# A change to a kernel

A Trainium2 kernel in raw Bass. Each change is traced through the code before it is run; then its result is given, and at the end why.

## The inputs

From the reference program:

~~~python
kernel_name = 'mk_adaln_d1_jaxref_r8_1d7159'
~~~

The reference program's inputs, by name, type and shape:

~~~text
L0_attn_x: float32 [16, 256, 128]
L0_attn_Wq: float32 [128, 128]
L0_attn_Wk: float32 [128, 128]
L0_attn_Wv: float32 [128, 128]
L0_attn_Wo: float32 [128, 128]
L0_ffn_Wqkv: float32 [6, 128, 3072]
L0_ffn_q_scale: float32 [6, 64]
L0_ffn_k_scale: float32 [6, 64]
L0_ffn_Wo: float32 [6, 1024, 128]
L0_ffn_ln_g: float32 [6, 128]
L0_ffn_ln_b: float32 [6, 128]
L0_ffn_W1: float32 [6, 128, 682]
L0_ffn_b1: float32 [6, 682]
L0_ffn_W2: float32 [6, 341, 128]
L0_ffn_b2: float32 [6, 128]
L0_c: float32 [16, 128]
L0_wmod: float32 [128, 768]
~~~

## The kernel

This version passes the check below. Parts that the changes do not touch are left out, as marked.

~~~python
from contextlib import ExitStack
import numpy as np
import concourse.bass as bass
from concourse import mybir
F32 = mybir.dt.float32
BF16 = mybir.dt.bfloat16
ACT = mybir.ActivationFunctionType
ALU = mybir.AluOpType
AX = mybir.AxisListType
P = 128
D = 128
B, S = 16, 256
TPB = S // P
NT = B * TPB
DEPTH = 6
H, DH = 16, 64
INNER = H * DH
PAIRS = H // 2
WIN = 32
WINS = P // WIN
BAND = 2 * WIN
F = 341
FCH = [(0, 128), (128, 128), (256, 85)]
HPC = 8
CH = HPC * DH
KQ = 4
AHEAD = 3
# ... lines 28 to 34 stand in the diff
ATT1_SCALE = float(D) ** -0.5
CR = 4
CHUNK_COL = [0, INNER, CH, INNER + CH]
def build(nc, a_x, a_wq, a_wk, a_wv, a_wo, f_wqkv, f_qs, f_ks, f_wo, f_g, f_b, f_w1, f_b1, f_w2, f_b2,
          c_in, wmod, ident_in, masks_in, center_in, rope_in, out):
    with ExitStack() as ctx:
        def sb(name, shape, dt=F32):
            return ctx.enter_context(nc.sbuf_tensor(name, shape, dt))
        def sem(name):
            return ctx.enter_context(nc.semaphore(name))
        def ps(name, n):
            return ctx.enter_context(nc.psum_tensor(name, [P, n, 512], F32))
        gp, tp, sp_, po, zp = ps("gp", 2), ps("tp", 1), ps("simp", 2), ps("po", 2), ps("zp", 1)
        bank = [gp[:, 0], gp[:, 1], tp[:, 0], sp_[:, 0], sp_[:, 1], po[:, 0], po[:, 1], zp[:, 0]]
        ident = sb("ident", [P, P])
        identb = sb("identb", [P, P], BF16)
        mask_f = sb("mask_f", [P, 2 * BAND + P])
        masks = sb("masks", [P, 2 * BAND + P], BF16)
        mask_first, mask_band, mask_causal = masks[:, 0:BAND], masks[:, BAND:2 * BAND], masks[:, 2 * BAND:]
        center = sb("center", [P, P])
        rope = sb("rope", [P, 4, TPB, DH])
# ... lines 56 to 59 left out
        x1 = sb("x1", [P, NT, D])
        gb = sb("gb", [P, B, D])
        w1q, w1k, w1v, w1o = (sb(f"w1{n}", [P, D]) for n in "qkvo")
        wmod_s = sb("wmod_s", [P, 6 * D])
        crow = sb("crow", [B, D])
        cT = sb("cT", [P, B])
        csig = sb("csig", [P, B])
        cden = sb("cden", [P, B])
        cinv = sb("cinv", [P, B])
        csilu = sb("csilu", [P, B])
        cb_l = sb("cb_l", [P, P])
        mod = sb("mod", [P, 6, D])
        gate_sign = sb("gate_sign", [P, 2, D])
# ... lines 73 to 84 left out
        p1T = sb("p1T", [P, 3 * P])
        wqkv = sb("wqkv", [P, 3 * INNER])
# ... lines 87 to 103 stand in the diff
        sq = sb("sq", [P, KQ, CH])
        prod = sb("prod", [P, 2, 2 * CH])
        rsum = sb("rsum", [P, KQ, CH])
        n2 = sb("n2", [P, KQ * HPC])
        n2g = sb("n2g", [P, KQ * HPC])
# ... lines 109 to 115 left out
        vw = sb("vw", [P, 2, WINS, CH])
# ... lines 117 to 122 left out
        xf = sb("xf", [P, TPB, D])
        xb = sb("xb", [P, TPB, D])
# ... lines 125 to 129 left out
        ha = sb("ha", [P, TPB, F])
        hg = sb("hg", [P, TPB, F])
# ... lines 132 to 137 stand in the diff
                size = int(np.prod(shape))
                view = flat[:, at:at + size]
                at += size
                yield view.rearrange("p (a b) -> p a b", b=shape[1]) if len(shape) == 2 else view
        mod_b, gate_sign_b, gate_pos_b, gate_abs_b, p1_b, cb_l_b = lend(v[:], (6, D), (2, D), (2, D), (2, D), (P + S,), (P,))
        mod, gate_sign, gate_pos, gate_abs, p1, cb_l = ([mod[:], mod_b], [gate_sign[:], gate_sign_b], [gate_pos[:], gate_pos_b], [gate_abs[:], gate_abs_b], [p1[:], p1_b], [cb_l[:], cb_l_b])
# ... lines 144 to 149 left out
        v1_a, o1T_a, att1_a, ga_a = lend(oT[:], (TPB, D), (S,), (TPB, D), (D,))
        v1_b, o1T_b, att1_b, ga_b = lend(sq[:], (TPB, D), (S,), (TPB, D), (D,))
# ... lines 152 to 158 stand in the diff
        x_full = sem("x_full")
        xs_begun = sem("xs_begun")
        tables_done = sem("tables_done")
        xs_ready, xT_done, yT_ready = (sem(n) for n in ("xs_ready", "xT_done", "yT_ready"))
        chunk_done, sq_done, prod_done, red_done = (sem(n) for n in ("chunk_done", "sq_done", "prod_done", "red_done"))
        guard_done, ln_done, y0_done, na_done, nb_done, rn_done = (
            sem(n) for n in ("guard_done", "ln_done", "y0_done", "na_done", "nb_done", "rn_done"))
        rsum_done, rot_done, turned, t_copied, v_done = (sem(n) for n in ("rsum_done", "rot_done", "turned", "t_copied", "v_done"))
        sims_begun, pv_begun, vw_free = sem("sims_begun"), sem("pv_begun"), sem("vw_free")
        vw_in = [sem(f"vw_in{u}") for u in range(2)]
        sims_done, max_done, sub_done, exp_done, sum_done, inv_done, norm_done = (
# ... lines 170 to 183 stand in the diff
            return slice(i, i + 1) if isinstance(i, int) else bass.ds(i, 1)
        def stream(eng, frame):
            def layer_frames(L):
                for f in range(AHEAD):
                    frame(L * B + f, f, L)
# ... lines 189 to 199 left out
        def edge(f, L, at):
            return isinstance(f, int) and f == at and not (isinstance(L, int) and L == DEPTH)
        def tile_at(f, back, s):
            return (f - back) % B * TPB + s if isinstance(f, int) else (f - back) * TPB + s
        block = ctx.enter_context(nc.Block())
        @block.sync
        def _(sp):
            for s in vw_in:
# ... lines 208 to 226 stand in the diff
                cols = slice(CHUNK_COL[k], CHUNK_COL[k] + CH)
                sp.dma_start(wqkv[:, cols], of(f_wqkv, L)[:, :, cols].rearrange("l p n -> p (l n)")).then_inc(wq_in[k], 16)
            def load_v(L):
                cols = slice(2 * INNER, 3 * INNER)
                sp.dma_start(wqkv[:, cols], of(f_wqkv, L)[:, :, cols].rearrange("l p n -> p (l n)")).then_inc(wv_in, 16)
            def load_wo(L):
                wo_rows = of(f_wo, L).rearrange("l (g c a d) n -> g a d (l c) n", g=2, c=4, a=2)
                for ab in range(2):
                    for g in range(2):
# ... lines 236 to 243 stand in the diff
            def bands(q, s):
                sp.wait_ge(pv_done, q * 2 + (s + CR - 1))
                sp.sem_inc(vw_free, 1)
                sp.wait_ge(v_done, q * 2 + (s + 1 + CR))
                for ab in range(2):
                    low, head = ab * DH, slice(ab * CH, (ab + 1) * CH)
                    for w in range(1, WINS):
                        sp.dma_start(vw[low:low + BAND, s, w], v[(w - 1) * WIN:(w + 1) * WIN, s, head]).then_inc(vw_in[s], 16)
                    sp.dma_start(vw[low + WIN:low + BAND, s, 0], v[0:WIN, s, head]).then_inc(vw_in[s], 16)
                    if s:
# ... lines 254 to 260 stand in the diff
                    for f in range(AHEAD):
# ... lines 262 to 274 stand in the diff
                    bands(q + 2, 0)
                    bands(q + 2, 1)
                with sp.Fori(AHEAD, B - 1) as j:
# ... lines 278 to 280 left out
            def next_qkv(L):
                for k in range(KQ):
                    sp.wait_ge(chunk_done, L * (6 * NT) + (k + 1 - 6 + CR))
                    load_qk(L, k)
                sp.wait_ge(chunk_done, L * (6 * NT) + CR)
                load_v(L)
            for k in range(KQ):
# ... lines 288 to 293 stand in the diff
                bands(L * B + (B - 1), 1)
            for i in range(4):
                part = slice(i * NT // 4, (i + 1) * NT // 4)
                sp.wait_ge(gated, i + 1)
                sp.dma_start(o_dram[:, part, :], x[:, part, :]).then_inc(out_done, 16)
            sp.wait_ge(out_done, 64)
        @block.gpsimd
        def _(pool):
            for s in (xs_ready, rsum_done, rot_done, norm_done, f_var, f_rstd, f_xb, f_hm):
                pool.sem_inc(s, CR)
            nc.gpsimd.memset(neg_half[:], -0.5).then_inc(pool_setup, 1)
            nc.gpsimd.memset(eps[:], EPS).then_inc(pool_setup, 1)
# ... lines 306 to 315 stand in the diff
                        nc.gpsimd.tensor_tensor(var1[u][:], ssq[u][:], eps[:, 0:TPB], ALU.add).then_inc(m_pool[u], 1)
                        pool.wait_ge(m_pool[u], j * GA + (2 * half + 1))
                        nc.gpsimd.tensor_tensor(rstd[u][:], var1[u][:], neg_half[:, 0:TPB], ALU.pow).then_inc(m_pool[u], 1)
            def load_x(q, s, f, back, L):
                pool.wait_ge(xT_done, q * 2 + (s + CR))
                if not (isinstance(L, int) and L == 0) or (isinstance(f, int) and f - back == B):
                    pool.wait_ge(f_fin, q * 2 + (s + 1 - NT + CR))
                pool.sem_inc(xs_begun, 1)
# ... lines 324 to 331 stand in the diff
                pool.wait_ge(prod_done, tile * KQ + (c + 1 + CR))
                pool.wait_ge(turned, tile * KQ + (c - 3 + CR))
                straight, crossed = (prod[:, c % 2, i * CH:(i + 1) * CH].rearrange("p (h x d) -> p h x d", x=2, d=DH // 2)
                                     for i in range(2))
                nc.gpsimd.tensor_tensor(rsum[:, c].rearrange("p (h x d) -> p h x d", x=2, d=DH // 2),
# ... lines 337 to 344 left out
            def normalise(q, s):
                pool.wait_ge(inv_done, q * 2 + (s + 1 + CR))
                p = pr[:, s].rearrange("p c (a k) -> p (c a) k", a=2)
                nc.gpsimd.tensor_tensor(p, p, pinv[:, :, None].to_broadcast([P, H, BAND]), ALU.mult).then_inc(norm_done, 1)
            def ffn_rstd(q):
                pool.wait_ge(f_ss, q + (1 + CR))
                nc.gpsimd.tensor_tensor(vaf[:], ssf[:], eps[:, 0:TPB], ALU.add).then_inc(f_var, 1)
# ... lines 352 to 361 stand in the diff
                pool.wait_ge(f_hT, q * 2 + (s - 1 + CR))
# ... lines 363 to 370 stand in the diff
                if new:
                    rotary_sum(q, 0, 0)
                if one:
                    normalise(q - 1, 0)
                if new:
# ... lines 376 to 379 left out
                    load_x(q + 1, 0, f, -1, L)
                    rotate(q, 0, 0)
                if two:
# ... lines 383 to 395 stand in the diff
                if two:
                    ffn_gated(q - 2, 0)
                    ffn_gated(q - 2, 1)
# ... lines 399 to 404 stand in the diff
            stream(pool, frame)
# ... lines 406 to 416 stand in the diff
                    nc.scalar.activation(mod[u][:, 3:6, :], bank[1 + 4 * u][:, 0:3 * D].rearrange("p (a d) -> p a d", d=D), ACT.Copy).then_inc(m_act[u], 1)
                for u in range(2):
# ... lines 419 to 424 stand in the diff
                for u in range(2):
                    act.wait_ge(m_pe[u], j * PA + 3)
                    nc.scalar.activation(q1T[u][:], bank[3 + 4 * u][:, 0:S], ACT.Copy).then_inc(m_act[u], 1)
                    nc.scalar.activation(k1T[u][:], bank[0 + 4 * u][:, 0:S], ACT.Copy).then_inc(m_act[u], 1)
                for u in range(2):
                    act.wait_ge(m_dve[u], j * DA + 16)
                    nc.scalar.activation(p1[u][:, 0:P], bank[2 + 4 * u][:, 0:P], ACT.Exp, scale=ATT1_SCALE, bias=nms1[u][:, 0:1],
                                         accum_out=sum1[u][:, 0:1]).then_inc(m_act[u], 1)
                    nc.scalar.activation(p1[u][:, P:P + S], bank[2 + 4 * u][:, P:P + S], ACT.Exp, scale=ATT1_SCALE, bias=nms1[u][:, 1:2],
# ... lines 434 to 449 left out
            def t_copy(q, s, c):
# ... lines 451 to 454 left out
                dst = kT[:, pairs, WIN + s * P:WIN + (s + 1) * P] if c % 2 else qT[:, pairs, :]
# ... lines 456 to 490 left out
            def ffn_squares(q):
                act.wait_ge(f_yc, q + (1 + CR))
                for i in range(TPB):
                    last = nc.scalar.activation(sqf[:, i, :], Z[:, i * P:(i + 1) * P], ACT.Square, scale=RMS_SCALE, accum_out=ssf[:, i:i + 1])
# ... lines 495 to 504 left out
            def frame(q, f, L):
# ... lines 506 to 514 left out
                if one:
                    t_copy(q - 1, 1, 0)
# ... lines 517 to 525 stand in the diff
                    square(q, 0, 3)
                if two:
# ... lines 528 to 564 left out
            nc.scalar.preload_act_table_set("natural_log_exp_and_others")
            y_copy(0, 0)
# ... lines 567 to 593 stand in the diff
                    nc.vector.tensor_scalar(nmean[u][:], tsum[u][:], -1.0 / D, None, ALU.mult).then_inc(m_dve[u], 1)
                    dve.wait_ge(m_dve[u], at + (first + 1))
# ... lines 596 to 602 stand in the diff
                    nc.vector.tensor_scalar(mod[u][:, 1::3, :], mod[u][:, 1::3, :], 1.0, None, ALU.add)
                    nc.vector.tensor_scalar(gate_pos[u][:], mod[u][:, 2::3, :], 0.25, None, ALU.max).then_inc(m_dve[u], 1)
                    nc.vector.tensor_scalar(gate_sign[u][:], mod[u][:, 2::3, :], 0.0, 2.0, ALU.is_ge, ALU.mult).then_inc(m_dve[u], 1)
                    dve.wait_ge(m_dve[u], at + 5)
                    nc.vector.scalar_tensor_tensor(out=gate_abs[u][:], in0=mod[u][:, 2::3, :], scalar=-1.0, in1=gate_pos[u][:],
                                                   op0=ALU.mult, op1=ALU.max).then_inc(m_dve[u], 1)
# ... lines 609 to 616 stand in the diff
                        nc.vector.scalar_tensor_tensor(out=h1[u][:, t, :], in0=xc[u][:, t, :], scalar=rstd[u][:, t:t + 1], in1=mod[u][:, 1, :],
                                                       op0=ALU.mult, op1=ALU.mult).then_inc(m_dve[u], 1)
                    dve.wait_ge(m_dve[u], at + 11)
                    nc.vector.tensor_tensor(h1s[u][:], h1[u][:], mod[u][:, 0:1, :].to_broadcast([P, TPB, D]), ALU.add).then_inc(m_dve[u], 1)
# ... lines 621 to 623 left out
                for u in range(2):
# ... lines 625 to 627 left out
                    dve.wait_ge(m_dve[u], at + 15)
                    nc.vector.tensor_scalar(nms1[u][:], nm1[u][:], ATT1_SCALE, None, ALU.mult).then_inc(m_dve[u], 1)
                for u in range(2):
                    dve.wait_ge(m_act[u], j * AA + 8)
                    nc.vector.reciprocal(rin1[u][:], sum1[u][:]).then_inc(m_dve[u], 1)
                    dve.wait_ge(m_dve[u], at + 17)
                    nc.vector.tensor_scalar(p1[u][:, 0:P], p1[u][:, 0:P], rin1[u][:, 0:1], None, ALU.mult).then_inc(m_dve[u], 1)
                    nc.vector.tensor_scalar(p1[u][:, P:P + S], p1[u][:, P:P + S], rin1[u][:, 1:2], None, ALU.mult).then_inc(m_dve[u], 1)
                for u in range(2):
                    dve.wait_ge(m_pe[u], j * PA + 7)
                    nc.vector.tensor_tensor(att1[u][:], bank[1 + 4 * u][:, 0:S].rearrange("p (t d) -> p t d", t=TPB),
                                            ga[u][:, None, :].to_broadcast([P, TPB, D]), ALU.mult).then_inc(m_dve[u], 1)
                    dve.wait_ge(m_dve[u], at + 20)
                    nc.vector.tensor_tensor(xn[u][:], x1[:, tiles[u], :], att1[u][:], ALU.add).then_inc(m_dve[u], 1)
                    dve.wait_ge(m_dve[u], at + 21)
                    centred(u, 22, xn[u][:])
                    nc.vector.tensor_copy(x1[:, tiles[u], :], xn[u][:])
                for u in range(2):
                    dve.wait_ge(m_pool[u], j * GA + 4)
                    for t in range(TPB):
                        nc.vector.scalar_tensor_tensor(out=h1[u][:, t, :], in0=xc[u][:, t, :], scalar=rstd[u][:, t:t + 1], in1=mod[u][:, 4, :],
# ... lines 649 to 662 stand in the diff
                nc.vector.tensor_reduce(n2[:, 2 * i * HPC:(2 * i + 2) * HPC],
                                        sq[:, 2 * i:2 * i + 2].rearrange("p c (h d) -> p (c h) d", d=DH), AX.X,
                                        ALU.add).then_inc(red_done, 1)
            def guard(q, s):
                dve.wait_ge(red_done, (q * 2 + s) * 2 + (2 + CR))
# ... lines 668 to 710 left out
            def ffn_value(q, s):
                dve.wait_ge(f_hm, q * 2 + (s - 1 + CR))
                dve.wait_ge(f_ha, q * 2 + (s + 1 + CR))
                nc.vector.scalar_tensor_tensor(out=ha[:, s], in0=G[1][:, 0:F], scalar=rsf[:, s:s + 1], in1=bias1[:, 0:F],
                                               op0=ALU.mult, op1=ALU.add).then_inc(f_hab, 1)
            def ffn_out(q, s, f, back):
                dve.wait_ge(f_xb, q + (1 + CR))
# ... lines 718 to 737 stand in the diff
                    ffn_out(q - 3, 1, f, 3)
# ... lines 739 to 762 stand in the diff
                if one:
# ... lines 764 to 774 stand in the diff
                    norms(q, 1, 0)
# ... lines 776 to 783 stand in the diff
                    maxima(q, 0)
                    shifted(q, 0)
# ... lines 786 to 793 left out
            for i in range(4):
                part = slice(i * NT // 4, (i + 1) * NT // 4)
                xo = x[:, part, :]
                dve.wait_ge(scaled, i + 1)
                nc.vector.tensor_tensor(xo, xo, x1[:, part, :], ALU.add).then_inc(gated, 1)
# ... lines 799 to 816 stand in the diff
                        last = nc.tensor.transpose(bank[2 + 4 * u][:, t * P:(t + 1) * P], h1s[u][:, t, :], ident[:])
# ... lines 818 to 823 stand in the diff
                        last = mm(bank[1 + 4 * u][:, t * D:(t + 1) * D], h1T[u][:, t * P:(t + 1) * P], w1v[:], start=True, stop=True)
                    last.then_inc(m_pe[u], 1)
                for u in range(2):
                    pe.wait_ge(m_act[u], j * AA + 6)
                    for q, k, at in ((0, 0, 0), (1, 0, 1), (1, 1, 2)):
                        o = bank[2 + 4 * u][:, at * P:(at + 1) * P]
                        if q == k:
                            mm(o, identb[:], mask_causal, start=True, stop=False)
                        last = mm(o, q1T[u][:, q * P:(q + 1) * P], k1T[u][:, k * P:(k + 1) * P], start=(q != k), stop=True)
                    last.then_inc(m_pe[u], 1)
                for u in range(2):
                    pe.wait_ge(m_dve[u], j * DA + 19)
                    for i in range(3):
                        last = nc.tensor.transpose(bank[3 + 4 * u][:, i * P:(i + 1) * P], p1[u][:, i * P:(i + 1) * P], ident[:])
                    last.then_inc(m_pe[u], 1)
# ... lines 839 to 843 left out
                for u in range(2):
                    pe.wait_ge(m_act[u], j * AA + 10)
                    for t in range(TPB):
                        last = mm(bank[1 + 4 * u][:, t * D:(t + 1) * D], o1T[u][:, t * P:(t + 1) * P], w1o[:], start=True, stop=True)
# ... lines 848 to 851 left out
            def chunk(q, s, c):
                if c < KQ:
                    last = mm(G[c % 2], yT[:, s, 0:P], wqkv[:, CHUNK_COL[c]:CHUNK_COL[c] + CH], start=True, stop=True)
                else:
                    heads = wqkv[:, 2 * INNER:3 * INNER].rearrange("p (c a d) -> p a c d", a=2, d=DH)[:, c % 2]
                    last = mm(G[c % 2].rearrange("p (c d) -> p c d", d=DH), yT[:, s, 0:P], heads, start=True, stop=True)
                last.then_inc(chunk_done, 1)
            def turn(q, s, c):
# ... lines 860 to 862 left out
                for i in range(4):
                    last = nc.tensor.transpose(T[:, i * P:(i + 1) * P], rsum[:, c, i * P:(i + 1) * P], ident[:])
# ... lines 865 to 922 left out
            def ffn_h_turn(q, s):
                pe.wait_ge(f_hm, q * 2 + (s + 1 + CR))
                for c, (at, size) in enumerate(FCH):
                    last = nc.tensor.transpose(T[0:size, c * P:(c + 1) * P], hm[:, s, at:at + size], ident[:])
                last.then_inc(f_hT, 1)
            def ffn_down(q, s):
                pe.wait_ge(f_hTc, q * 2 + (s + 1 + CR))
                for c, (at, size) in enumerate(FCH):
                    last = mm(Z[:, 0:D], hT[0:size, s, c * P:(c + 1) * P], w2[0:size, c, :], start=(c == 0), stop=(c == 2))
                last.then_inc(f_z, 1)
            def frame(q, f, L):
# ... lines 934 to 963 left out
                if new:
                    if first:
# ... lines 966 to 977 stand in the diff
                    if three:
                        pe.wait_ge(f_fin, (q - 3) * 2 + (2 + CR))
# ... lines 980 to 982 left out
                if new:
                    if first:
                        pe.wait_ge(wq_in[3], L * 16 + 16)
                    pe.wait_ge(prod_done, q * (2 * KQ) + (2 + CR))
                    chunk(q, 0, 3)
                if two:
# ... lines 989 to 1000 stand in the diff
                    if first:
                        pe.wait_ge(wv_in, L * 16 + 16)
                    pe.wait_ge(prod_done, q * (2 * KQ) + (3 + CR))
# ... lines 1004 to 1017 left out
                if two:
                    if tail == 1:
                        pe.wait_ge(f_hgb, (q - 3) * 2 + (2 + CR))
# ... lines 1021 to 1026 stand in the diff
                    turn(q, 0, 0)
                    pe.wait_ge(yT_ready, q * 2 + (2 + CR))
                    if two:
# ... lines 1030 to 1099 left out
    ident = np.eye(P, dtype=f32)
# ... lines 1101 to 1104 left out
    masks = np.concatenate([first, own, prev, own, np.where(np.arange(P)[None, :] > q, f32(MASKED), f32(0))], 1).astype(f32)
    center = (ident - f32(1.0 / D)).astype(f32)
    half = np.arange(0, DH, 2, dtype=f32)
# ... lines 1108 to 1113 left out
    scale = np.power(base[None, :], power[:, None], dtype=f32)
    scale = np.concatenate([scale, scale], -1)
# ... lines 1116 to 1118 left out
    rope = np.stack([cos * inv, sin * inv, cos * scale * f32(QK_SCALE), sin * scale * f32(QK_SCALE)], 0)
    rope = rope.reshape(4, TPB, P, DH).transpose(2, 0, 1, 3)
# ... lines 1121 to 1137 left out
~~~

## The check

Each version is built for the chip and then run in the instruction-level simulator with its race detector on. The run must end, and the outputs must be finite and agree with the reference within bounds. A version can fail by a data race, a semaphore race, a deadlock, NaN or inf, wrong values, a read of memory that it has not written, or a refusal by the build. The simulator fills memory that was never written with NaN and refuses most reads of bytes that still belong to an earlier tile.

## Change 1, to the kernel above

~~~diff
--- before.py
+++ after.py
@@ -28,7 +28,7 @@
 MASKED = -1.0e25
 EPS = 1e-5
 RMS_SCALE = float(D) ** -0.5
-POOL_SETUP = 7
+POOL_SETUP = 6
 LN_SCALE = 65536.0
 LN_BIAS = 8.0 * float(np.log(2.0))
 QK_SCALE = 8.0
@@ -87,17 +87,12 @@
         wo = sb("wo", [P, PAIRS, D])
         qsb = sb("qsb", [P, DEPTH, DH])
         ksb = sb("ksb", [P, DEPTH, DH])
-        tables = sb("tables", [P, 4, TPB, DH])
-        w1 = sb("w1", [P, 2 * F])
-        w1g = sb("w1g", [P, 2 * F])
+        tables = sb("tables", [P, 2, 4, TPB, DH])
         w1c = sb("w1c", [P, 2 * F])
         w2 = sb("w2", [P, 3, D])
         lng = sb("lng", [P, DEPTH])
         lnb = sb("lnb", [P, DEPTH])
-        lnb_l = sb("lnb_l", [P, P])
-        b1r = sb("b1r", [P, 2 * F])
         b2all = sb("b2all", [P, DEPTH, D])
-        b2r = sb("b2r", [P, D])
         bias1 = sb("bias1", [P, 2 * F])
         xs = sb("xs", [P, D])
         yT = sb("yT", [P, 2, P + 1])
@@ -132,6 +127,12 @@
         gg = sb("gg", [P, TPB, F])
         hm = sb("hm", [P, TPB, F])
         hT = sb("hT", [P, TPB, 3 * P])
+        w1c_dram = nc.dram_tensor("w1c_all", (DEPTH, P, 2 * F), F32)
+        b1c_dram = nc.dram_tensor("b1c_all", (DEPTH, 2 * F), F32)
+        w1_all = x[:].rearrange("p a b -> p (a b)")[:, 0:DEPTH * 2 * F].rearrange("p (l n) -> p l n", l=DEPTH)
+        b1_all = vw[:].rearrange("p s w n -> p (s w n)")[0:1, 0:DEPTH * 2 * F].rearrange("p (l n) -> p l n", l=DEPTH)
+        w1g = [hg[:].rearrange("p a b -> p (a b)"), gg[:].rearrange("p a b -> p (a b)")]
+        w1n = [ha[:].rearrange("p a b -> p (a b)"), hm[:].rearrange("p a b -> p (a b)")]
         def lend(buf, *shapes):
             flat, at = buf.rearrange("p a b -> p (a b)"), 0
             for shape in shapes:
@@ -152,7 +153,10 @@
         v1, o1T, att1, ga = ([v1_a, v1_b], [o1T_a, o1T_b], [att1_a, att1_b], [ga_a, ga_b])
         p1T_b, = lend(rsum[:], (3 * P,))
         p1T, = ([p1T[:], p1T_b],)
-        const_in, out_done, wv_in, wo_in, w1_in, w2_in = (sem(n) for n in ("const_in", "out_done", "wv_in", "wo_in", "w1_in", "w2_in"))
+        c_in_done, const_in, rest_in, prep_in, out_done, wv_in, wo_in, w1_in, w2_in = (
+            sem(n) for n in ("c_in_done", "const_in", "rest_in", "prep_in", "out_done", "wv_in", "wo_in", "w1_in", "w2_in"))
+        x_in = [sem(f"x_in{i}") for i in range(4)]
+        w1_out, b1_out = [sem(f"w1_out{i}") for i in range(2)], sem("b1_out")
         wq_in = [sem(f"wq_in{k}") for k in range(KQ)]
         pool_setup, dve_setup, pe_setup, act_setup = (sem(n) for n in ("pool_setup", "dve_setup", "pe_setup", "act_setup"))
         m_act, m_dve, m_pe, m_pool = ([sem(f"{n}{u}") for u in range(2)] for n in ("m_act", "m_dve", "m_pe", "m_pool"))
@@ -170,14 +174,14 @@
             sem(n) for n in ("sims_done", "max_done", "sub_done", "exp_done", "sum_done", "inv_done", "norm_done"))
         pturn_done, pt_copied, pv_done, o_copied, wo_done, x_upd = (
             sem(n) for n in ("pturn_done", "pt_copied", "pv_done", "o_copied", "wo_done", "x_upd"))
-        w1g_done, w1c_mm, w1c_done, bias_mm, bias_done, b2_done = (
-            sem(n) for n in ("w1g_done", "w1c_mm", "w1c_done", "bias_mm", "bias_done", "b2_done"))
+        w1g_done, w1c_mm, w1c_done, bias_mm, bias_done, vw_zero = (
+            sem(n) for n in ("w1g_done", "w1c_mm", "w1c_done", "bias_mm", "bias_done", "vw_zero"))
         f_xT, f_yT, f_yc, f_ss, f_var, f_rstd, f_xb = (sem(n) for n in ("f_xT", "f_yT", "f_yc", "f_ss", "f_var", "f_rstd", "f_xb"))
         f_hg, f_ha, f_hgb, f_hab, f_gelu, f_hm, f_hT, f_hTc, f_z, f_fin = (
             sem(n) for n in ("f_hg", "f_ha", "f_hgb", "f_hab", "f_gelu", "f_hm", "f_hT", "f_hTc", "f_z", "f_fin"))
         scaled, gated = sem("scaled"), sem("gated")
         G, T, SIM, PO, Z = bank[0:2], bank[2], bank[3:5], bank[5:7], bank[7]
-        N_CONST = 15 + 2 * DEPTH
+        N_CONST, N_REST, N_PREP = 6, 5, 2 + 2 * DEPTH
         VW_PER_TILE = (128, 160)
         DA, AA, PA, GA = 26, 12, 7, 4
         def at_tile(i):
@@ -208,19 +212,27 @@
                 sp.sem_inc(s, CR)
             x_dram = a_x.rearrange("b (t p) d -> p (b t) d", p=P)
             o_dram = out.rearrange("b (t p) d -> p (b t) d", p=P)
-            for dst, src in ((crow[:], c_in), (ident[:], ident_in), (wmod_s[:], wmod), (mask_f[:], masks_in),
-                             (w1q[:], a_wq), (w1k[:], a_wk), (w1v[:], a_wv), (w1o[:], a_wo),
-                             (center[:], center_in), (rope[:], rope_in)):
+            def load_x(i):
+                part = slice(i * NT // 4, (i + 1) * NT // 4)
+                sp.dma_start(x1[:, part, :], x_dram[:, part, :]).then_inc(x_in[i], 16)
+            for dst, src in ((crow[:], c_in), (ident[:], ident_in)):
+                sp.dma_start(dst, src).then_inc(c_in_done, 16)
+            load_x(0)
+            for dst, src in ((wmod_s[:], wmod), (mask_f[:], masks_in),
+                             (w1q[:], a_wq), (w1k[:], a_wk), (w1v[:], a_wv), (w1o[:], a_wo)):
                 sp.dma_start(dst, src).then_inc(const_in, 16)
-            for i in range(2):
-                half = slice(i * NT // 2, (i + 1) * NT // 2)
-                sp.dma_start(x1[:, half, :], x_dram[:, half, :]).then_inc(const_in, 16)
+            sp.dma_start(w1_all, f_w1.rearrange("l p n -> p l n")).then_inc(prep_in, 16)
+            sp.dma_start(b1_all, f_b1.rearrange("(o l) n -> o l n", o=1)).then_inc(prep_in, 16)
+            for i in range(DEPTH):
+                sp.dma_start(lng[:, i:i + 1], f_g[i:i + 1].rearrange("l p -> p l")).then_inc(prep_in, 16)
+                sp.dma_start(lnb[:, i:i + 1], f_b[i:i + 1].rearrange("l p -> p l")).then_inc(prep_in, 16)
+            for dst, src in ((center[:], center_in), (rope[:], rope_in)):
+                sp.dma_start(dst, src).then_inc(rest_in, 16)
             for dst, src in ((qsb, f_qs), (ksb, f_ks), (b2all, f_b2)):
                 sp.dma_start(dst[:].rearrange("p l d -> p (l d)"),
-                             src.rearrange("(o l) d -> o (l d)", o=1).to_broadcast([P, DEPTH * dst.shape[2]])).then_inc(const_in, 16)
-            for i in range(DEPTH):
-                sp.dma_start(lng[:, i:i + 1], f_g[i:i + 1].rearrange("l p -> p l")).then_inc(const_in, 16)
-                sp.dma_start(lnb[:, i:i + 1], f_b[i:i + 1].rearrange("l p -> p l")).then_inc(const_in, 16)
+                             src.rearrange("(o l) d -> o (l d)", o=1).to_broadcast([P, DEPTH * dst.shape[2]])).then_inc(rest_in, 16)
+            for i in range(1, 4):
+                load_x(i)
             def of(w, L):
                 return (w[L:L + 1] if isinstance(L, int) else w[bass.ds(L, 1)])
             def load_qk(L, k):
@@ -236,8 +248,13 @@
                         low = (g + ab) % 2 * DH
                         sp.dma_start(wo[low:low + DH, 4 * ab:4 * ab + 4, :], wo_rows[g, ab]).then_inc(wo_in, 16)
             def load_w1(L):
-                sp.dma_start(w1[:], of(f_w1, L).rearrange("l p n -> p (l n)")).then_inc(w1_in, 16)
-                sp.dma_start(b1r[:], of(f_b1, L).to_broadcast([P, 2 * F])).then_inc(w1_in, 16)
+                sp.dma_start(w1c[:], w1c_dram[L]).then_inc(w1_in, 16)
+                sp.dma_start(bias1[:], b1c_dram[L:L + 1].to_broadcast([P, 2 * F])).then_inc(w1_in, 16)
+            def store_w1(L):
+                sp.wait_ge(w1c_done, L + 1)
+                sp.dma_start(w1c_dram[L], w1n[L % 2]).then_inc(w1_out[L % 2], 16)
+                sp.wait_ge(bias_done, L + 1)
+                sp.dma_start(b1c_dram[L:L + 1], b1_all[:, L]).then_inc(b1_out, 16)
             def load_w2(L):
                 sp.dma_start(w2[:, 0:2, :], of(f_w2, L)[:, 0:2 * P].rearrange("l (c p) n -> p (l c) n", p=P)).then_inc(w2_in, 16)
                 sp.dma_start(w2[0:F - 2 * P, 2, :], of(f_w2, L)[:, 2 * P:F].rearrange("l p n -> p (l n)")).then_inc(w2_in, 16)
@@ -254,7 +271,7 @@
                         sp.dma_start(vw[low:low + WIN, 1, 0], v[P - WIN:P, 0, head]).then_inc(vw_in[1], 16)
             def layer_loads(L):
                 q = L * B
-                if isinstance(L, int) and L == 0:
+                if L == 0:
                     load_w1(0)
                     load_wo(0)
                     load_w2(0)
@@ -262,13 +279,13 @@
                         bands(q + f, 0)
                         bands(q + f, 1)
                 else:
-                    sp.wait_ge(bias_done, L + CR)
-                    load_w1(L)
                     bands(q, 0)
                     bands(q, 1)
                     sp.wait_ge(wo_done, q * 2 + CR)
                     load_wo(L)
                     bands(q + 1, 0)
+                    sp.wait_ge(f_hab, q * 2 + CR)
+                    load_w1(L)
                     bands(q + 1, 1)
                     sp.wait_ge(f_z, q * 2 + CR)
                     load_w2(L)
@@ -288,6 +305,12 @@
                 load_qk(0, k)
             load_v(0)
             for L in range(DEPTH):
+                store_w1(L)
+            for i in range(2):
+                sp.wait_ge(w1_out[i], 16 * DEPTH // 2)
+            sp.wait_ge(b1_out, 16 * DEPTH)
+            sp.wait_ge(vw_zero, 1)
+            for L in range(DEPTH):
                 layer_loads(L)
                 if L < DEPTH - 1:
                     next_qkv(L + 1)
@@ -306,10 +329,15 @@
             nc.gpsimd.memset(yTf[:, 0:1], 0.0).then_inc(pool_setup, 1)
             nc.gpsimd.memset(yT[:, :, 0:1], 0.0).then_inc(pool_setup, 1)
             nc.gpsimd.memset(kT[:, :, 0:WIN], 0.0).then_inc(pool_setup, 1)
-            nc.gpsimd.memset(vw[:, 0, 0, :], 0.0).then_inc(pool_setup, 1)
             nc.gpsimd.memset(ln_bias[:], LN_BIAS).then_inc(pool_setup, 1)
             pool.wait_ge(pool_setup, POOL_SETUP)
-            with pool.Fori(0, B // 2) as j:
+            pool.wait_ge(rest_in, 16 * N_REST)
+            pool.wait_ge(prep_in, 16 * N_PREP)
+            for j in range(B // 2):
+                if j < DEPTH:
+                    if j > 1:
+                        pool.wait_ge(w1c_mm, j - 1)
+                    nc.gpsimd.tensor_tensor(w1g[j % 2], w1_all[:, j], lng[:, j:j + 1].to_broadcast([P, 2 * F]), ALU.mult).then_inc(w1g_done, 1)
                 for half in range(2):
                     for u in range(2):
                         pool.wait_ge(m_act[u], j * AA + (3, AA)[half])
@@ -324,8 +352,8 @@
                 nc.gpsimd.tensor_copy(xs[:], x[:, at_tile(tile_at(f, back, s)), :].rearrange("p a d -> p (a d)")).then_inc(xs_ready, 1)
             def new_tables(L):
                 for i, scale in ((2, qsb), (0, ksb)):
-                    row = scale[:, at_tile(L), :].to_broadcast([P, 2 * TPB, DH])
-                    nc.gpsimd.tensor_tensor(tables[:, i:i + 2].rearrange("p a t d -> p (a t) d"),
+                    row = scale[:, L:L + 1, :].to_broadcast([P, 2 * TPB, DH])
+                    nc.gpsimd.tensor_tensor(tables[:, L % 2, i:i + 2].rearrange("p a t d -> p (a t) d"),
                                             rope[:, i:i + 2].rearrange("p a t d -> p (a t) d"), row, ALU.mult).then_inc(tables_done, 1)
             def rotary_sum(q, s, c):
                 tile = q * 2 + s
@@ -352,10 +380,10 @@
                 pool.wait_ge(f_var, q + (1 + CR))
                 pool.wait_ge(f_hab, q * 2 + CR)
                 nc.gpsimd.tensor_tensor(rsf[:], vaf[:], neg_half[:, 0:TPB], ALU.pow).then_inc(f_rstd, 1)
-            def ffn_residual(q):
+            def ffn_residual(q, L):
                 pool.wait_ge(x_upd, q * 2 + (2 + CR))
                 pool.wait_ge(f_fin, q * 2 + CR)
-                nc.gpsimd.tensor_tensor(xb[:], xf[:], b2r[:, None, :].to_broadcast([P, TPB, D]), ALU.add).then_inc(f_xb, 1)
+                nc.gpsimd.tensor_tensor(xb[:], xf[:], b2all[:, L:L + 1, :].to_broadcast([P, TPB, D]), ALU.add).then_inc(f_xb, 1)
             def ffn_gated(q, s):
                 pool.wait_ge(f_gelu, q + (1 + CR))
                 pool.wait_ge(f_hab, q * 2 + (s + 1 + CR))
@@ -363,8 +391,6 @@
                 nc.gpsimd.tensor_tensor(hm[:, s], ha[:, s], gg[:, s], ALU.mult).then_inc(f_hm, 1)
             def frame(q, f, L):
                 new, one, two = has(0, f, L), has(1, f, L), has(2, f, L)
-                if edge(f, L, 0):
-                    new_tables(L)
                 if one:
                     rotate(q - 1, 1, 0)
                     rotate(q - 1, 1, 1)
@@ -383,13 +409,10 @@
                     ffn_rstd(q - 2)
                 if new:
                     rotate(q, 0, 1)
-                if edge(f, L, 2):
-                    nc.gpsimd.tensor_copy(b2r[:], b2all[:, at_tile(L), :].rearrange("p a d -> p (a d)")).then_inc(b2_done, 1)
-                    pool.wait_ge(b2_done, L + 1)
                 if one:
                     normalise(q - 1, 1)
                 if two:
-                    ffn_residual(q - 2)
+                    ffn_residual(q - 2, L - 1 if isinstance(f, int) and f < 2 else L)
                 if new:
                     rotary_sum(q, 1, 0)
                     rotary_sum(q, 1, 1)
@@ -399,6 +422,11 @@
                 if new:
                     rotary_sum(q, 1, 2)
                     rotary_sum(q, 1, 3)
+                if edge(f, L, 2) and L < DEPTH - 1:
+                    new_tables(L + 1)
+            pool.wait_ge(b1_out, 16 * DEPTH)
+            nc.gpsimd.memset(vw[:, 0, 0, :], 0.0).then_inc(vw_zero, 1)
+            new_tables(0)
             pool.wait_ge(x_full, B)
             pool.sem_inc(xs_begun, 1)
             nc.gpsimd.tensor_copy(xs[:], x[:, 0, :]).then_inc(xs_ready, 1)
@@ -406,11 +434,11 @@
         @block.scalar
         def _(act):
             for s in (yT_ready, sq_done, ln_done, y0_done, t_copied, v_done, exp_done, pt_copied, o_copied,
-                      w1c_done, f_yT, f_ss, f_gelu, f_hTc):
+                      f_yT, f_ss, f_gelu, f_hTc):
                 act.sem_inc(s, CR)
-            act.wait_ge(dve_setup, 11)
+            act.wait_ge(dve_setup, 10)
             nc.scalar.activation(csig[:], cT[:], ACT.Exp, scale=-1.0).then_inc(act_setup, 1)
-            with act.Fori(0, B // 2) as j:
+            for j in range(B // 2):
                 for u in range(2):
                     act.wait_ge(m_pe[u], j * PA + 1)
                     nc.scalar.activation(mod[u][:, 0:3, :], bank[0 + 4 * u][:, 0:3 * D].rearrange("p (a d) -> p a d", d=D), ACT.Copy)
@@ -419,6 +447,13 @@
                     act.wait_ge(m_dve[u], j * DA + 4)
                     nc.scalar.activation(sqj[u][:, 0, :], xc[u][:, 0, :], ACT.Square, scale=RMS_SCALE, accum_out=ssq[u][:, 0:1]).then_inc(m_act[u], 1)
                     nc.scalar.activation(sqj[u][:, 1, :], xc[u][:, 1, :], ACT.Square, scale=RMS_SCALE, accum_out=ssq[u][:, 1:2]).then_inc(m_act[u], 1)
+                if j < DEPTH:
+                    act.wait_ge(w1c_mm, j + 1)
+                    if j > 1:
+                        act.wait_ge(w1_out[j % 2], 16 * (j // 2))
+                    for u in range(2):
+                        last = nc.scalar.activation(w1n[j % 2][:, u * F:(u + 1) * F], bank[3 + 4 * u][:, 0:F], ACT.Copy)
+                    last.then_inc(w1c_done, 1)
                 for u in range(2):
                     act.wait_ge(m_pe[u], j * PA + 2)
                     nc.scalar.activation(h1T[u][:], bank[2 + 4 * u][:, 0:S], ACT.Copy).then_inc(m_act[u], 1)
@@ -517,9 +552,6 @@
                     t_copy(q - 1, 1, 1)
                 if new:
                     square(q, 0, 2)
-                if edge(f, L, 2):
-                    act.wait_ge(w1c_mm, L + (1 + CR))
-                    nc.scalar.activation(w1c[:].rearrange("p (a n) -> p a n", a=2), po[:, :, 0:F], ACT.Copy).then_inc(w1c_done, 1)
                 if one:
                     t_copy(q - 1, 1, 2)
                 if new:
@@ -567,27 +599,32 @@
             stream(act, frame)
         @block.vector
         def _(dve):
-            for s in (red_done, prod_done, guard_done, na_done, nb_done, rn_done, max_done, sub_done, sum_done, inv_done, x_upd, w1g_done, bias_done,
+            for s in (red_done, prod_done, guard_done, na_done, nb_done, rn_done, max_done, sub_done, sum_done, inv_done, x_upd,
                       f_hgb, f_hab, f_fin):
                 dve.sem_inc(s, CR)
             for i in range(8):
                 nc.vector.memset(bank[i], 0.0).then_inc(dve_setup, 1)
-            dve.wait_ge(const_in, 16 * N_CONST)
+            dve.wait_ge(c_in_done, 32)
             nc.vector.tensor_copy(identb[:], ident[:]).then_inc(dve_setup, 1)
-            nc.vector.tensor_copy(masks[:], mask_f[:]).then_inc(dve_setup, 1)
             dve.wait_ge(pe_setup, 1)
             nc.vector.tensor_copy(cT[:], bank[0][:, 0:B]).then_inc(dve_setup, 1)
             dve.wait_ge(act_setup, 1)
             nc.vector.tensor_scalar(cden[:], csig[:], 1.0, None, ALU.add).then_inc(dve_setup, 1)
+            dve.wait_ge(dve_setup, 11)
+            nc.vector.reciprocal(cinv[:], cden[:]).then_inc(dve_setup, 1)
             dve.wait_ge(dve_setup, 12)
-            nc.vector.reciprocal(cinv[:], cden[:]).then_inc(dve_setup, 1)
+            nc.vector.tensor_tensor(csilu[:], cT[:], cinv[:], ALU.mult).then_inc(dve_setup, 1)
             dve.wait_ge(dve_setup, 13)
-            nc.vector.tensor_tensor(csilu[:], cT[:], cinv[:], ALU.mult).then_inc(dve_setup, 1)
-            dve.wait_ge(dve_setup, 14)
-            with dve.Fori(0, B // 2) as j:
+            dve.wait_ge(const_in, 16 * N_CONST)
+            nc.vector.tensor_copy(masks[:], mask_f[:]).then_inc(dve_setup, 1)
+            for j in range(B // 2):
                 at = j * DA
-                tiles = [bass.ds(j * (2 * TPB) + u * TPB, TPB) for u in range(2)]
-                rows = [bass.ds(j * (2 * TPB) + u * TPB, TPB) for u in range(2)]
+                if j % 2 == 0:
+                    dve.wait_ge(x_in[j // 2], 16)
+                if j == 0:
+                    dve.wait_ge(prep_in, 16 * N_PREP)
+                tiles = [slice(j * (2 * TPB) + u * TPB, j * (2 * TPB) + u * TPB + TPB) for u in range(2)]
+                rows = [slice(j * (2 * TPB) + u * TPB, j * (2 * TPB) + u * TPB + TPB) for u in range(2)]
                 def centred(u, first, src):
                     nc.vector.tensor_reduce(tsum[u][:], src, AX.X, ALU.add).then_inc(m_dve[u], 1)
                     dve.wait_ge(m_dve[u], at + first)
@@ -596,7 +633,7 @@
                     nc.vector.tensor_tensor(xc[u][:], src, nmean[u][:, :, None].to_broadcast([P, TPB, D]),
                                             ALU.add).then_inc(m_dve[u], 1)
                 for u in range(2):
-                    nc.vector.tensor_copy(cb_l[u][:], csilu[:, bass.ds(j * 2 + u, 1)].to_broadcast([P, P])).then_inc(m_dve[u], 1)
+                    nc.vector.tensor_copy(cb_l[u][:], csilu[:, j * 2 + u:j * 2 + u + 1].to_broadcast([P, P])).then_inc(m_dve[u], 1)
                     centred(u, 2, x1[:, tiles[u], :])
                 for u in range(2):
                     dve.wait_ge(m_act[u], j * AA + 1)
@@ -609,8 +646,14 @@
                     dve.wait_ge(m_dve[u], at + 7)
                     nc.vector.scalar_tensor_tensor(out=ga[u][:], in0=gate_sign[u][:, 0, :], scalar=-1.0, in1=gate_abs[u][:, 0, :],
                                                    op0=ALU.add, op1=ALU.mult).then_inc(m_dve[u], 1)
-                    nc.vector.scalar_tensor_tensor(out=gb[:, bass.ds(j * 2 + u, 1), :].rearrange("p a d -> p (a d)"), in0=gate_sign[u][:, 1, :],
+                    nc.vector.scalar_tensor_tensor(out=gb[:, j * 2 + u:j * 2 + u + 1, :].rearrange("p a d -> p (a d)"), in0=gate_sign[u][:, 1, :],
                                                    scalar=-1.0, in1=gate_abs[u][:, 1, :], op0=ALU.add, op1=ALU.mult).then_inc(m_dve[u], 1)
+                if j < DEPTH:
+                    dve.wait_ge(bias_mm, j + 1)
+                    for u in range(2):
+                        cols = slice(u * F, (u + 1) * F)
+                        last = nc.vector.tensor_tensor(b1_all[:, j, cols], bank[2 + 4 * u][0:1, 0:F], b1_all[:, j, cols], ALU.add)
+                    last.then_inc(bias_done, 1)
                 for u in range(2):
                     dve.wait_ge(m_pool[u], j * GA + 2)
                     for t in range(TPB):
@@ -649,14 +692,14 @@
                                                        op0=ALU.mult, op1=ALU.mult).then_inc(m_dve[u], 1)
                     dve.wait_ge(m_dve[u], at + 26)
                     nc.vector.tensor_tensor(x[:, rows[u], :], h1[u][:], mod[u][:, 3:4, :].to_broadcast([P, TPB, D]), ALU.add).then_inc(x_full, 1)
-            def products(q, s, c):
+            def products(q, s, c, L):
                 tile = q * 2 + s
                 dve.wait_ge(sq_done, tile * KQ + (c + 1 + CR))
                 dve.wait_ge(rsum_done, tile * KQ + (c - 1 + CR))
                 at = 2 - 2 * (c % 2)
                 nc.vector.tensor_tensor(prod[:, c % 2].rearrange("p (w h d) -> p w h d", w=2, d=DH),
                                         G[c % 2][:, None, :].to_broadcast([P, 2, CH]).rearrange("p w (h d) -> p w h d", d=DH),
-                                        tables[:, at:at + 2, s, None, :].to_broadcast([P, 2, HPC, DH]),
+                                        tables[:, L % 2, at:at + 2, s, None, :].to_broadcast([P, 2, HPC, DH]),
                                         ALU.mult).then_inc(prod_done, 1)
             def norms(q, s, i):
                 dve.wait_ge(sq_done, (q * 2 + s) * KQ + (2 * i + 2 + CR))
@@ -718,20 +761,12 @@
                 dve.wait_ge(f_z, q * 2 + (s + 1 + CR))
                 nc.vector.tensor_tensor(x[:, at_tile(tile_at(f, back, s)), :].rearrange("p a d -> p (a d)"), Z[:, 0:D], xb[:, s, :],
                                         ALU.add).then_inc(f_fin, 1)
-            def ffn_weights(L):
-                dve.wait_ge(w1_in, L * 32 + 32)
-                nc.vector.tensor_scalar(w1g[:], w1[:], lng[:, at_tile(L)], None, ALU.mult)
-                nc.vector.tensor_copy(lnb_l[:], lnb[:, at_tile(L)].to_broadcast([P, P])).then_inc(w1g_done, 1)
-            def ffn_bias(L):
-                dve.wait_ge(bias_mm, L + (1 + CR))
-                nc.vector.tensor_tensor(bias1[:].rearrange("p (a n) -> p a n", a=2), po[:, :, 0:F],
-                                        b1r[:].rearrange("p (a n) -> p a n", a=2), ALU.add).then_inc(bias_done, 1)
             def frame(q, f, L):
                 new, one, two, three = (has(k, f, L) for k in range(4))
                 if edge(f, L, 0):
                     dve.wait_ge(tables_done, L * 2 + 2)
                 if new:
-                    products(q, 0, 0)
+                    products(q, 0, 0, L)
                 if one:
                     sums(q - 1, 0)
                 if three:
@@ -739,24 +774,22 @@
                 if one:
                     inverses(q - 1, 0)
                 if new:
-                    products(q, 0, 1)
+                    products(q, 0, 1, L)
                     norms(q, 0, 0)
                 if two:
                     update(q - 2, 1, f, 2)
                 if new:
-                    products(q, 0, 2)
-                    products(q, 0, 3)
-                if edge(f, L, 2):
-                    ffn_bias(L)
+                    products(q, 0, 2, L)
+                    products(q, 0, 3, L)
                 if new:
                     norms(q, 0, 1)
                     guard(q, 0)
                     newton(q, 0)
-                if edge(f, L, 1):
-                    ffn_weights(L)
                 if one:
                     maxima(q - 1, 1)
                     shifted(q - 1, 1)
+                if edge(f, L, 2):
+                    dve.wait_ge(w1_in, L * 32 + 32)
                 if two:
                     ffn_gate(q - 2, 0)
                     ffn_value(q - 2, 0)
@@ -764,11 +797,11 @@
                     sums(q - 1, 1)
                     inverses(q - 1, 1)
                 if new:
-                    products(q, 1, 0)
+                    products(q, 1, 0, L)
                 if two:
                     ffn_gate(q - 2, 1)
                 if new:
-                    products(q, 1, 1)
+                    products(q, 1, 1, L)
                 if two:
                     ffn_value(q - 2, 1)
                 if new:
@@ -776,8 +809,8 @@
                 if one:
                     update(q - 1, 0, f, 1)
                 if new:
-                    products(q, 1, 2)
-                    products(q, 1, 3)
+                    products(q, 1, 2, L)
+                    products(q, 1, 3, L)
                     norms(q, 1, 1)
                     guard(q, 1)
                     newton(q, 1)
@@ -799,18 +832,31 @@
         @block.tensor
         def _(pe):
             for s in (xT_done, chunk_done, turned, sims_done, pturn_done, pv_done, wo_done,
-                      w1c_mm, bias_mm, f_xT, f_yc, f_hg, f_ha, f_hT, f_z):
+                      f_xT, f_yc, f_hg, f_ha, f_hT, f_z):
                 pe.sem_inc(s, CR)
             mm = nc.tensor.matmul
+            pe.wait_ge(c_in_done, 32)
+            pe.wait_ge(dve_setup, 8)
+            nc.tensor.transpose(bank[0][:, 0:B], crow[:], ident[0:B, 0:B]).then_inc(pe_setup, 1)
+            pe.wait_ge(dve_setup, 14)
             pe.wait_ge(const_in, 16 * N_CONST)
-            pe.wait_ge(dve_setup, 10)
             pe.wait_ge(pool_setup, POOL_SETUP)
-            nc.tensor.transpose(bank[0][:, 0:B], crow[:], ident[0:B, 0:B]).then_inc(pe_setup, 1)
-            with pe.Fori(0, B // 2) as j:
+            for j in range(B // 2):
                 for u in range(2):
                     pe.wait_ge(m_dve[u], j * DA + 1)
                     mm(bank[0 + 4 * u][:, 0:3 * D], cb_l[u][:], wmod_s[:, 0:3 * D], start=True, stop=True)
                     mm(bank[1 + 4 * u][:, 0:3 * D], cb_l[u][:], wmod_s[:, 3 * D:6 * D], start=True, stop=True).then_inc(m_pe[u], 1)
+                if j < DEPTH:
+                    pe.wait_ge(w1g_done, j + 1)
+                    if j == 0:
+                        pe.wait_ge(rest_in, 16 * N_REST)
+                        pe.wait_ge(prep_in, 16 * N_PREP)
+                    for u in range(2):
+                        last = mm(bank[3 + 4 * u][:, 0:F], center[:], w1g[j % 2][:, u * F:(u + 1) * F], start=True, stop=True)
+                    last.then_inc(w1c_mm, 1)
+                    for u in range(2):
+                        last = mm(bank[2 + 4 * u][0:1, 0:F], lnb[:, j:j + 1], w1_all[:, j, u * F:(u + 1) * F], start=True, stop=True)
+                    last.then_inc(bias_mm, 1)
                 for u in range(2):
                     pe.wait_ge(m_dve[u], j * DA + 12)
                     for t in range(TPB):
@@ -818,6 +864,8 @@
                     last.then_inc(m_pe[u], 1)
                 for u in range(2):
                     pe.wait_ge(m_act[u], j * AA + 4)
+                    if j < DEPTH:
+                        pe.wait_ge(w1c_done, j + 1)
                     mm(bank[3 + 4 * u][:, 0:S], w1q[:], h1T[u][:], start=True, stop=True)
                     mm(bank[0 + 4 * u][:, 0:S], w1k[:], h1T[u][:], start=True, stop=True)
                     for t in range(TPB):
@@ -966,12 +1014,6 @@
                         pe.wait_ge(wq_in[2], L * 16 + 16)
                     pe.wait_ge(prod_done, q * (2 * KQ) + (1 + CR))
                     chunk(q, 0, 2)
-                if edge(f, L, 2):
-                    pe.wait_ge(o_copied, q * 2 + (CR - 2))
-                    pe.wait_ge(w1g_done, L + (1 + CR))
-                    for i in range(2):
-                        last = mm(PO[i][:, 0:F], center[:], w1g[:, i * F:(i + 1) * F], start=True, stop=True)
-                    last.then_inc(w1c_mm, 1)
                 if one:
                     turn(q - 1, 1, 1)
                 if two:
@@ -989,12 +1031,6 @@
                     ffn_x_turn(q - 2)
                 if one:
                     turn(q - 1, 1, 3)
-                if edge(f, L, 2):
-                    pe.wait_ge(w1c_done, L + (1 + CR))
-                    for i in range(2):
-                        last = mm(PO[i][:, 0:F], lnb_l[:], w1[:, i * F:(i + 1) * F], start=True, stop=True)
-                    last.then_inc(bias_mm, 1)
-                    pe.wait_ge(bias_done, L + (1 + CR))
                 if one:
                     p_turn(q - 1, 0)
                 if new:
@@ -1021,6 +1057,8 @@
                         pe.wait_ge(f_hab, (q - 3) * 2 + (2 + CR))
                     else:
                         pe.wait_ge(v_done, q * 2 + ((1 if new else 0) + CR))
+                    if edge(f, L, 2):
+                        pe.wait_ge(w1_in, L * 32 + 32)
                     ffn_gates(0)
                     ffn_values(0)
                 if new:
~~~

### Trace

1. The hunks, in order.
   - `POOL_SETUP` goes 7 to 6.
   - `tables` gains a leading slot dimension of 2. `w1`, `w1g`, `lnb_l`, `b1r` and `b2r` go.
   - New names: DRAM `w1c_dram` and `b1c_dram`; aliases `w1_all` (in `x`), `b1_all` (in partition 0 of `vw`), `w1g` (in `hg`, `gg`), `w1n` (in `ha`, `hm`).
   - New semaphores: `c_in_done`, `rest_in`, `prep_in`, `x_in`, `w1_out`, `b1_out`, `vw_zero`. `b2_done` goes. The constant counts become 6, 5 and 14.
   - Sync: input loads are regrouped; `load_w1` reads from DRAM; `store_w1` is new; `load_w1(L)` moves behind `f_hab`.
   - Pool: weight scaling inside the first phase; `new_tables` a layer ahead; the `vw` memset moves; the residual reads `b2all`.
   - Scalar, vector, tensor: first-phase loops are unrolled; weight folding joins them (banks 3, 7 and 2, 6); the edge blocks of the layers go; `w1_in` waits are added.

2. Setup counts. The remaining pool memsets are `neg_half`, `eps`, `yTf`, `yT`, `kT`, `ln_bias`: 6, equal to `POOL_SETUP`. On vector: 8 bank memsets, `identb` 9, `cT` 10, `cden` 11, `cinv` 12, `csilu` 13, `masks` 14. Scalar waits 10 before reading `cT`. Vector waits 11 before `cinv` and 12 before `csilu`. Tensor waits 8 before its first transpose and 14 before the loop. All match.

3. DMA counts. `c_in_done`: `crow` and `ident`, 32. `const_in`: `wmod_s`, `mask_f` and four weights, 6. `prep_in`: 2 + 12 = 14. `rest_in`: `center`, `rope`, `qsb`, `ksb`, `b2all`, 5. Every wait is for the full total, so no partial completion can satisfy one; the Trainium skill's DMA page warns that an intermediate count proves nothing. `x_in[i]` covers 8 tiles, two trips of 4, and vector waits at even j on `x_in[j // 2]`. Closed.

4. Does `w1_all` survive in `x`? It needs 6 × 682 = 4092 of 4096 columns. Trip j writes `x` at columns 512j to 512j+511. Layer j+1 begins at 682j+682, always beyond that. At j = 0 the write covers 0–511, inside layer 0; at j = 3 it covers 1536–2047, ending at the edge of layer 3 (2046). So only layers up to j are touched. Before that write, vector passes `dve.wait_ge(bias_mm, j + 1)`; tensor raises it after `w1g_done, j + 1` and after its own reads of `w1_all[:, j]`. The pool read and tensor read are therefore both finished. For j = 6 and 7 all layers are consumed. The load itself is covered by `prep_in` on vector. Closed.

5. `w1g` slots. Pool at j = 2 rewrites `hg` after `w1c_mm >= 1`, so tensor's j = 0 read is done; at j = 5 it waits 4, covering trip 3. The bias matmul reads `w1_all`, not `w1g`. Closed.

6. `w1n` slots. Scalar at j = 2 waits `w1_out[0] >= 16`, at j = 3 `w1_out[1] >= 16`, at j = 4 `w1_out[0] >= 32`. The store of layer 2 cannot start until `w1c_done >= 3`, which follows the wait for store 0, so no two stores mix on one semaphore. The final wait is 16 × 6 // 2 = 48 per slot. `w1c_done`, `bias_done`, `w1c_mm`, `bias_mm` and `w1g_done` all lost their `CR` seeds, and all waits lost `CR`. Closed.

7. Banks. Could tensor overwrite bank 3 or 7 while something reads it? In trip j-1 its last tensor writes are the `p1` transposes, whose copy feeds matmuls before `pe.wait_ge(m_act[u], j * AA + 10)`; the lines of that copy are partly left out, but this later wait stands after them. In the same trip, the write of `w1q` products to bank 3 waits `w1c_done, j + 1`. Bank 2 takes the row `[0:1, 0:F]`; vector reads it before producing `h1s`, and the transposes wait for `j * DA + 12`, after that read on vector's strict FIFO queue. Every folding matmul starts with `start=True`. The bias add has one PSUM input and one SBUF input, both at partition 0. Closed.

8. Is there a cycle in trip j? Tensor needs `m_dve >= j*DA+1`, then `w1g_done >= j+1`. Pool raises that at the head of trip j, needing only its trip j-1 and `w1c_mm >= j-1`. Vector then needs `bias_mm`, scalar `w1c_mm`. Sync, having issued unblocked loads, waits `w1c_done` and `bias_done` of each layer in turn. Scalar at j = 2 needs store 0, which needs nothing past trip 0; store 1's wait on `bias_done >= 2` is met in trip 1. No cycle.

9. `b1_all` in `vw`. 4092 of 2·4·512 = 4096 columns on partition 0. Six stores reach `b1_out` 96; pool waits 96, then clears `vw[:, 0, 0, :]` and raises `vw_zero`; sync waits it before any `bands`. Readers of `vw` come behind `vw_in`, raised by DMAs issued after that. Pool finishes all eight trips before waiting, so sync can progress. Closed.

10. DRAM round trip. `load_w1(0)` follows the full `w1_out` and `b1_out` waits, so written data has landed. Shapes agree: `[P, 682]` and a broadcast `[1, 682]`. `ha`, `hm`, `hg` and `gg` are next written by the layers' feed-forward, behind vector's `dve.wait_ge(w1_in, L * 32 + 32)`, hence behind the stores.

11. Later layers. `load_w1(L)` waits `f_hab >= q*2 + CR`, meaning both values of the previous layer's last frame are taken. Tensor's use of `w1c` precedes `f_ha`, and vector's gate reads of `bias1` precede the last value op. That count is reached in frame f = 1, and the new data is needed at f = 2. Ahead on sync are only `bands(q, ·)`, `load_wo` and `bands(q + 1, 0)`, the last needing `v_done` of frame q+1's first tile. `bands(q + 1, 1)` comes after the load, but its tile is consumed in a later frame than f = 1. No cycle appears. Tensor also waits on `w1_in` before `ffn_gates(0)` at f = 2.

12. `tables`. Layer L+1's slot is written at the end of frame f = 2 of layer L, after `rotary_sum(q, 1, 3)` waits on a product of layer L; layer L-1's products on vector are thus done. `tables_done` is 2 per layer and vector waits `L * 2 + 2`. Slot 0 for layer 0 is written before streaming, after `rest_in`.

13. `ffn_residual` uses `L - 1` for f < 2 and `L` otherwise: frames 0 and 1 of layer 1 finish layer 0's residuals; the tail with L = 6 uses row 5. Correct. `L % 2` and `L:L + 1` need a Python layer number on every engine; the loop in `stream` is left out, while sync's own layer loop is `for L in range(DEPTH)`. The second left-out place is lines 144–149, which may lend other buffers to the first phase; the printed lends are `v`, `oT`, `sq` and `rsum`, none of the new aliases.

14. Removed waits. The edge blocks on PO took `o_copied`, `w1c_done` and `bias_done` with them; they protected the folding matmuls and reads in PO, and middle frames run without them. Space falls: five buffers of 9,208 bytes go and 2,048 come.

15. Weighing. No fault follows from the printed lines. The riskiest new access is `w1_all` inside `x` while vector fills `x`; `dve.wait_ge(bias_mm, j + 1)` with the 512 against 682 column stride closes it. The remaining doubt lies in the unprinted lends and the layer loop. Forecast: it passes.

Verdict before the run: it passes the check (chance of passing: 80 in 100).

### Result

The version passed the check. It also gave the right result on a Trainium2 chip.

## Why change 1 passed

A near version failed with a data race:

~~~text
PsumBankConflict: PSUM bank conflict (core 0): Activation READ(po) and the earlier PE WRITE(po) both use PSUM bank 6, partitions 0-31, and nothing orders them: the earlier instruction is PE instruction #15 and engine Activation is only synchronized with PE instructions through #9.
Prior Instruction I-12550 :  PE Matmult out=[dt.float32@po_set+896:[[1024, 128], [1, 42]]] in=[dt.float32@hg_set+640:[[682, 128], [1, 42]], dt.float32@center_set:[[128, 128], [1, 128]]] start_tensor_calc=True stop_tensor_calc=True tile_size=(128, 128) tile_position=(0, 0)  update:S[w1c_mm]++1
[cut]
~~~

From that version to this one (the hunks that bear on the fault; 2 others are left out):

~~~diff
--- before.py
+++ after.py
@@ -134,6 +134,4 @@
         w1g = [hg[:].rearrange("p a b -> p (a b)"), gg[:].rearrange("p a b -> p (a b)")]
         w1n = [ha[:].rearrange("p a b -> p (a b)"), hm[:].rearrange("p a b -> p (a b)")]
-        side = [buf[:, :, 3 * P:] for buf in (gp, sp_, po)]
-        SIDE = [(i, a, min(P, 2 * F - (2 * i + a) * P)) for i in range(3) for a in range(2)]
         def lend(buf, *shapes):
             flat, at = buf.rearrange("p a b -> p (a b)"), 0
@@ -450,18 +448,18 @@
                     nc.scalar.activation(sqj[u][:, 0, :], xc[u][:, 0, :], ACT.Square, scale=RMS_SCALE, accum_out=ssq[u][:, 0:1]).then_inc(m_act[u], 1)
                     nc.scalar.activation(sqj[u][:, 1, :], xc[u][:, 1, :], ACT.Square, scale=RMS_SCALE, accum_out=ssq[u][:, 1:2]).then_inc(m_act[u], 1)
-                for u in range(2):
-                    act.wait_ge(m_pe[u], j * PA + 2)
-                    nc.scalar.activation(h1T[u][:], bank[2 + 4 * u][:, 0:S], ACT.Copy).then_inc(m_act[u], 1)
-                for u in range(2):
-                    act.wait_ge(m_pe[u], j * PA + 3)
-                    nc.scalar.activation(q1T[u][:], bank[3 + 4 * u][:, 0:S], ACT.Copy).then_inc(m_act[u], 1)
-                    nc.scalar.activation(k1T[u][:], bank[0 + 4 * u][:, 0:S], ACT.Copy).then_inc(m_act[u], 1)
                 if j < DEPTH:
                     act.wait_ge(w1c_mm, j + 1)
                     if j > 1:
                         act.wait_ge(w1_out[j % 2], 16 * (j // 2))
-                    for i, a, size in SIDE:
-                        last = nc.scalar.activation(w1n[j % 2][:, (2 * i + a) * P:(2 * i + a) * P + size], side[i][:, a, 0:size], ACT.Copy)
+                    for u in range(2):
+                        last = nc.scalar.activation(w1n[j % 2][:, u * F:(u + 1) * F], bank[3 + 4 * u][:, 0:F], ACT.Copy)
                     last.then_inc(w1c_done, 1)
+                for u in range(2):
+                    act.wait_ge(m_pe[u], j * PA + 2)
+                    nc.scalar.activation(h1T[u][:], bank[2 + 4 * u][:, 0:S], ACT.Copy).then_inc(m_act[u], 1)
+                for u in range(2):
+                    act.wait_ge(m_pe[u], j * PA + 3)
+                    nc.scalar.activation(q1T[u][:], bank[3 + 4 * u][:, 0:S], ACT.Copy).then_inc(m_act[u], 1)
+                    nc.scalar.activation(k1T[u][:], bank[0 + 4 * u][:, 0:S], ACT.Copy).then_inc(m_act[u], 1)
                 for u in range(2):
                     act.wait_ge(m_dve[u], j * DA + 16)
@@ -651,4 +649,10 @@
                     nc.vector.scalar_tensor_tensor(out=gb[:, j * 2 + u:j * 2 + u + 1, :].rearrange("p a d -> p (a d)"), in0=gate_sign[u][:, 1, :],
                                                    scalar=-1.0, in1=gate_abs[u][:, 1, :], op0=ALU.add, op1=ALU.mult).then_inc(m_dve[u], 1)
+                if j < DEPTH:
+                    dve.wait_ge(bias_mm, j + 1)
+                    for u in range(2):
+                        cols = slice(u * F, (u + 1) * F)
+                        last = nc.vector.tensor_tensor(b1_all[:, j, cols], bank[2 + 4 * u][0:1, 0:F], b1_all[:, j, cols], ALU.add)
+                    last.then_inc(bias_done, 1)
                 for u in range(2):
                     dve.wait_ge(m_pool[u], j * GA + 2)
@@ -849,9 +847,4 @@
                     mm(bank[0 + 4 * u][:, 0:3 * D], cb_l[u][:], wmod_s[:, 0:3 * D], start=True, stop=True)
                     mm(bank[1 + 4 * u][:, 0:3 * D], cb_l[u][:], wmod_s[:, 3 * D:6 * D], start=True, stop=True).then_inc(m_pe[u], 1)
-                for u in range(2):
-                    pe.wait_ge(m_dve[u], j * DA + 12)
-                    for t in range(TPB):
-                        last = nc.tensor.transpose(bank[2 + 4 * u][:, t * P:(t + 1) * P], h1s[u][:, t, :], ident[:])
-                    last.then_inc(m_pe[u], 1)
                 if j < DEPTH:
                     pe.wait_ge(w1g_done, j + 1)
@@ -859,12 +852,19 @@
                         pe.wait_ge(rest_in, 16 * N_REST)
                         pe.wait_ge(prep_in, 16 * N_PREP)
-                    else:
-                        pe.wait_ge(bias_done, j)
-                    for i, a, size in SIDE:
-                        at = (2 * i + a) * P
-                        last = mm(side[i][:, a, 0:size], center[:], w1g[j % 2][:, at:at + size], start=True, stop=True, skip_group_check=True)
+                    for u in range(2):
+                        last = mm(bank[3 + 4 * u][:, 0:F], center[:], w1g[j % 2][:, u * F:(u + 1) * F], start=True, stop=True)
                     last.then_inc(w1c_mm, 1)
+                    for u in range(2):
+                        last = mm(bank[2 + 4 * u][0:1, 0:F], lnb[:, j:j + 1], w1_all[:, j, u * F:(u + 1) * F], start=True, stop=True)
+                    last.then_inc(bias_mm, 1)
+                for u in range(2):
+                    pe.wait_ge(m_dve[u], j * DA + 12)
+                    for t in range(TPB):
+                        last = nc.tensor.transpose(bank[2 + 4 * u][:, t * P:(t + 1) * P], h1s[u][:, t, :], ident[:])
+                    last.then_inc(m_pe[u], 1)
                 for u in range(2):
                     pe.wait_ge(m_act[u], j * AA + 4)
+                    if j < DEPTH:
+                        pe.wait_ge(w1c_done, j + 1)
                     mm(bank[3 + 4 * u][:, 0:S], w1q[:], h1T[u][:], start=True, stop=True)
                     mm(bank[0 + 4 * u][:, 0:S], w1k[:], h1T[u][:], start=True, stop=True)
~~~

The place where the near version broke was PSUM. The folding matmuls share banks with the first phase, and no engine may touch a bank and quadrant while another engine does.

Here the weight fold writes banks 3 and 7 and the bias row banks 2 and 6, before the transposes. Scalar reads 3 and 7 only after `act.wait_ge(w1c_mm, j + 1)`, and the next writes there wait `pe.wait_ge(w1c_done, j + 1)`. Vector reads 2 and 6 after `bias_mm`. The transposes into them wait `m_dve[u] >= j * DA + 12`, raised by `h1s`, which follows that read in vector's queue.

The near version transposed first, then wrote columns from `3 * P` of six banks. The message's `po_set+896` is 512 + 384: bank 6, last piece, 682 − 640 = 42 columns. Up to that write tensor issues one setup transpose and then, in the first trip, four modulation matmuls, four transposes and six pieces: #9 is the last transpose, #15 the last piece. The other side, on scalar, is the `h1T` copy of `bank[2 + 4 * u]` for u = 1, whose wait `j * PA + 2` is met at #9.

The message names the bank and the partitions, and the Trainium skill's PSUM page gives the rule: bank and quadrant count, and disjoint columns do not help.

The trace in hindsight. The forecast was right. Step 7 decided it: it names `w1c_done, j + 1` and `j * DA + 12`, the waits that keep the reused banks in order. 

Step 15 ranked `w1_all` inside `x` first, while the near run failed on the banks of step 7. Step 7's account of the previous trip's `p1` copy rests on left-out lines, as do step 13's layer loop and unseen lends. The pass settles these for the simulator, and the chip gave the right result.

To carry over. When new matmuls are slipped into a phase that already uses all PSUM banks, check by bank and quadrant, not by columns, that each one waits for the other engines' reads of that bank, and that the next writer waits for the new reader.
